# A change to a kernel

A Trainium2 kernel in Tile for eight cores. Each change is traced through the code before it is run; then its result is given, and at the end why.

## The inputs

From the reference program:

~~~python
kernel_name = 'mk_adaln_d1_jaxref_r8_f899e5'
~~~

The reference program's inputs, by name, type and shape, before any split over the cores:

~~~text
L0_attn_x: bfloat16 [8, 512, 128]
L0_attn_w_qkv: bfloat16 [384, 128]
L0_attn_w_swiglu: bfloat16 [256, 128]
L0_attn_w_out: bfloat16 [128, 128]
L0_ffn_gate_w: bfloat16 [16, 128]
L0_ffn_w1: bfloat16 [16, 128, 512]
L0_ffn_w2: bfloat16 [16, 512, 128]
L0_c: bfloat16 [8, 128]
L0_wmod: bfloat16 [128, 768]
~~~

## The kernel

This version passes the check below.

~~~python
import concourse.bass as bass
from concourse import mybir
from concourse.libnrt import PhysicalAddress
from concourse.replica_groups import get_dma_mask_from_physical, logical_to_physical_core_id
F32 = mybir.dt.float32
F32R = mybir.dt.float32r
BF = mybir.dt.bfloat16
I32 = mybir.dt.int32
I16 = mybir.dt.int16
ACT = mybir.ActivationFunctionType
OP = mybir.AluOpType
ET = mybir.EngineType
AX = mybir.AxisListType
RMS_EPS = 1.1920929e-07
LN_EPS = 1e-5
NE = 16
NG = 8
CAP = 320.0
PAD = 64.0
Z = 32
ORDER = [7, 1, 2, 3, 4, 5, 6, 0]
HS = [slice(0, 256), slice(256, 512)]
HP = [slice(0, 320), slice(320, 512)]
def input_shard_spec():
    return {
        "L0_attn_x": (("core_a", "core_b", "hbm"), None, None),
        "L0_c": (("core_a", "core_b", "hbm"), None),
    }
def kernel(tc, ins, outs):
    nc = tc.nc
    engines = {ET.PE, ET.Activation, ET.DVE, ET.Pool, ET.SP}
    with tc.tile_pool(name="s", bufs=1) as sp, tc.manual_schedule(engines=engines):
        k = {}
        with psum(tc, "p1") as pp:
            attention_and_routing(tc, nc, sp, pp, ins, k)
        with psum(tc, "p2") as pp:
            experts(tc, nc, sp, pp, k)
        with psum(tc, "p3") as pp:
            combine(tc, nc, sp, pp, k)
        gather(tc, nc, outs[0], k)
def psum(tc, name):
    return tc.tile_pool(name=name, bufs=1, space=bass.MemoryType.PSUM, reuse_waits="tile")
def bank(pp, tag, dt=F32, shape=(128, 512)):
    t = pp.tile([128, 2048 // mybir.dt.size(dt)], dt, name=tag, tag=tag)
    n = 1
    for d in shape[1:]:
        n *= d
    ap = t[:, 0:n]
    return ap.rearrange("p (a b) -> p a b", a=shape[1]) if len(shape) == 3 else ap
def ebank(pp, dt, shape):
    t = pp.tile([128, 512], dt, name="E", tag="E", bufs=2)
    n = shape[-1] * (shape[1] if len(shape) == 3 else 1)
    return t[:, 0:n].rearrange("p (a b) -> p a b", a=shape[1]) if len(shape) == 3 else t[:, 0:n]
def over_e(ap2):
    return ap2.rearrange("p (j o) -> p j o", o=1).broadcast_to([128, 4, NE])
def over_j(ap2):
    return ap2.rearrange("p (o e) -> p o e", o=1).broadcast_to([128, 4, NE])
def attention_and_routing(tc, nc, sp, pp, ins, K):
    V, S, G, T = nc.vector, nc.scalar, nc.gpsimd, nc.tensor
    x = ins["L0_attn_x"]
    def st(shape, dt, name):
        K[name] = sp.tile(shape, dt, name=name)
        return K[name]
    def ps(i, dt=F32, shape=(128, 512)):
        return bank(pp, "b%d" % i, dt, shape)
    xt = st([128, 4, 128], BF, "xt")
    nc.sync.dma_start(out=xt[:], in_=x[0, :, :].rearrange("(p j) d -> p j d", j=4))
    ccol = st([128, 1], BF, "ccol")
    S.dma_start(out=ccol[:], in_=ins["L0_c"][0, :].rearrange("(p o) -> p o", o=1))
    wq = st([128, 3, 128], BF, "wq")
    nc.sync.dma_start(out=wq[:], in_=ins["L0_attn_w_qkv"][:, :].rearrange("(a p) d -> p a d", p=128))
    wm = st([128, 768], BF, "wm")
    S.dma_start(out=wm[:], in_=ins["L0_wmod"][:, :])
    S.preload_act_table_set("natural_log_exp_and_others")
    ws = st([128, 2, 128], BF, "ws")
    nc.sync.dma_start(out=ws[:], in_=ins["L0_attn_w_swiglu"][:, :].rearrange("(a p) d -> p a d", p=128))
    wo = st([128, 128], BF, "wo")
    nc.sync.dma_start(out=wo[:], in_=ins["L0_attn_w_out"][:, :])
    gw = st([128, 128], BF, "gw")
    V.memset(gw[:], 0.0)
    nc.sync.dma_start(out=gw[:NE, :], in_=ins["L0_ffn_gate_w"][:, :])
    w1 = st([128, NE, 512], BF, "w1")
    w2 = st([128, NE, 4, 128], BF, "w2")
    for h in range(2):
        es = slice(h * 8, h * 8 + 8)
        nc.sync.dma_start(out=w1[:, es, :], in_=ins["L0_ffn_w1"][es, :, :].rearrange("e d f -> d e f"))
        nc.sync.dma_start(
            out=w2[:, es, :, :],
            in_=ins["L0_ffn_w2"][es, :, :].rearrange("e (p c) d -> p e c d", c=4),
        )
    onesf = st([128, 128], F32, "onesf")
    G.memset(onesf[:], 1.0)
    cint = st([1, 4], I32, "cint")
    for i, c in enumerate((1, 2, 512, -1)):
        G.memset(cint[:, i:i + 1], c)
    ident = st([128, 128], F32, "ident")
    G.affine_select(out=ident[:], in_=onesf[:], pattern=[[-1, 128]], channel_multiplier=1,
                    base=0, compare_op=OP.is_equal, fill=0.0)
    cst = st([128, 4], F32, "cst")
    V.memset(cst[:, 0:1], LN_EPS)
    V.memset(cst[:, 1:2], 1e-6)
    zb = st([128, 128], BF, "zb")
    V.memset(zb[:].bitcast(F32), 0.0)
    onesr = st([128, 2], F32R, "onesr")
    V.tensor_copy(out=onesr[:], in_=onesf[:, 0:2])
    identb = st([128, 128], BF, "identb")
    V.tensor_copy(out=identb[:], in_=ident[:])
    nidentb = st([128, 128], BF, "nidentb")
    V.tensor_scalar(out=nidentb[:], in0=ident[:], scalar1=-1.0, scalar2=None, op0=OP.mult)
    trs = st([128, 7, 128], F32R, "trs")
    ob = onesf[:].rearrange("p (o b) -> p o b", o=1)
    G.affine_select(out=trs[:, 0:3, :], in_=ob.broadcast_to([128, 3, 128]), pattern=[[0, 3], [1, 128]],
                    channel_multiplier=-1, base=0, compare_op=OP.is_gt, fill=0.0)
    G.affine_select(out=trs[:, 3:7, :], in_=ob.broadcast_to([128, 4, 128]), pattern=[[0, 4], [1, 128]],
                    channel_multiplier=-1, base=0, compare_op=OP.is_ge, fill=0.0)
    trsv = trs[:].rearrange("p a b -> p (a b)")
    ones128 = st([128, 128], F32, "ones128")
    G.memset(ones128[:], 1.0 / 128)
    RX = st([128, 144], F32R, "RX")
    G.tensor_copy(out=RX[:, 0:128], in_=ident[:])
    iot_i = st([128, 512], I32, "iot_i")
    G.iota(iot_i[:], pattern=[[1, 512]], base=0, channel_multiplier=0)
    iot16 = st([128, 512], I16, "iot16")
    G.tensor_copy(out=iot16[:], in_=iot_i[:])
    iotf = st([128, NE], F32, "iotf")
    G.tensor_copy(out=iotf[:], in_=iot_i[:, 0:NE])
    iop_i = st([128, 4], I32, "iop_i")
    G.iota(iop_i[:], pattern=[[128, 4]], base=0, channel_multiplier=1)
    iop = st([128, 4], F32, "iop")
    G.tensor_copy(out=iop[:], in_=iop_i[:])
    trisb = st([128, 128], BF, "trisb")
    G.tensor_copy(out=trisb[:], in_=trs[:, 0, :].bitcast(F32))
    onesb = st([128, 128], BF, "onesb")
    G.memset(onesb[:], 1.0)
    ones1r = st([1, 128], F32R, "ones1r")
    G.tensor_copy(out=ones1r[:], in_=onesf[0:1, :])
    why = "counts are clamped to the buffer sizes"
    def regs(eng_t, src, lo=0, hi=512):
        _, v = nc.values_load_multi_w_load_instructions(
            src, engines=[eng_t], min_val=lo, max_val=hi, skip_runtime_bounds_check_because=why)
        return v
    def warm(i, n):
        d = ps(i)
        for _ in range(n):
            T.matmul(d[:, 0:128], lhsT=zb[:], rhs=zb[:], start=True, stop=True)
    t1, _, _, tm1 = regs(ET.PE, cint[:], -1)
    warm(7, 16)
    xTp = ps(3, BF)
    for j in range(4):
        T.transpose(xTp[:, j * 128:(j + 1) * 128], xt[:, j, :], identb[:])
    cf = st([128, 6], F32, "cf")
    sc2 = st([128, 2], BF, "sc2")
    bs = st([128, 4, 6], F32, "bs")
    mv = st([128, 4, 2], F32, "mv")
    V.bn_stats(out=bs[:, 0, :], in_=xt[:, 0, :])
    V.tensor_scalar(out=cf[:, 0:1], in0=ccol[:], scalar1=-80.0, scalar2=None, op0=OP.max)
    for j in range(1, 4):
        V.bn_stats(out=bs[:, j, :], in_=xt[:, j, :])
    for j in range(4):
        V.bn_aggr(out=mv[:, j, :], in_=bs[:, j, :])
    xT = st([128, 512], F32R, "xT")
    S.activation(cf[:, 1:2], cf[:, 0:1], ACT.Exp, scale=-1.0)
    S.activation(cf[:, 2:3], cf[:, 1:2], ACT.Ln, bias=onesf[:, 0:1])
    S.activation(xT[:, HS[0]], xTp[:, HS[0]], ACT.Copy)
    S.activation(cf[:, 3:4], cf[:, 2:3], ACT.Exp, scale=-1.0)
    ls = st([128, 4], F32, "ls")
    S.activation(ls[:], mv[:, :, 1], ACT.Ln, bias=cst[:, 0:1])
    rstd = st([128, 4], F32, "rstd")
    S.activation(rstd[:], ls[:], ACT.Exp, scale=-0.5)
    V.tensor_tensor(out=sc2[:, 0:1], in0=ccol[:], in1=cf[:, 3:4], op=OP.mult)
    V.tensor_tensor(out=cf[:, 4:5], in0=ccol[:], in1=cf[:, 3:4], op=OP.mult)
    V.tensor_tensor(out=sc2[:, 1:2], in0=cf[:, 4:5], in1=sc2[:, 0:1], op=OP.subtract)
    xn = st([128, 4, 128], F32, "xn")
    nb1 = st([128, 4], F32, "nb1")
    V.scalar_tensor_tensor(out=nb1[:], in0=mv[:, :, 0], scalar=-1.0, in1=rstd[:], op0=OP.mult, op1=OP.mult)
    def xnorm(j):
        V.tensor_scalar(out=xn[:, j, :], in0=xt[:, j, :], scalar1=mv[:, j, 0:1], scalar2=rstd[:, j:j + 1],
                        op0=OP.subtract, op1=OP.mult)
    xnorm(0)
    G.tensor_scalar(out=xn[:, 2, :], in0=xt[:, 2, :], scalar1=mv[:, 2, 0:1], scalar2=rstd[:, 2:3],
                    op0=OP.subtract, op1=OP.mult)
    xnorm(1)
    S.activation(xn[:, 3, :], xt[:, 3, :], ACT.Identity, scale=rstd[:, 3:4], bias=nb1[:, 3:4])
    ohp = st([128, 4, 128], BF, "ohp")
    G.memset(ohp[:], 0.0)
    hp = st([128, 1024 + Z], BF, "hp")
    G.memset(hp[:].bitcast(F32), 0.0)
    eo = st([128, 1024], BF, "eo")
    G.memset(eo[:].bitcast(F32), 0.0)
    el = st([128, 512], BF, "el")
    G.memset(el[:].bitcast(F32), 0.0)
    er = st([128, 512], BF, "er")
    G.memset(er[:].bitcast(F32), 0.0)
    for i in range(4):
        eg = st([128, 1024], BF, "eg%d" % i)
        G.memset(eg[:].bitcast(F32), 0.0)
    ctab = st([128, 16], F32, "ctab")
    G.memset(ctab[:, 0:8], 1.0)
    G.memset(ctab[:, 8:16], 0.0)
    cmask = st([128, 8], F32, "cmask")
    pidv = G.partition_id()
    G.tensor_copy(out=cmask[:], in_=ctab[:, bass.ds(8 - pidv, 8)])
    allf = st([128, 8, 512], BF, "allf")
    G.memset(allf[:].bitcast(F32), 0.0)
    warm(7, 4)
    pw = ps(0, shape=(128, 3, 128))
    for a in range(3):
        T.matmul(pw[:, a, :], lhsT=wq[:, a, :], rhs=identb[:] if a else nidentb[:], start=True, stop=True)
    warm(7, 6)
    pw2 = ps(2, BF, (128, 3, 128))
    for a in range(2):
        T.transpose(pw2[:, a, :], ws[:, a, :], identb[:])
    warm(7, 1)
    pm = ps(1, shape=(128, 6, 2))
    for i in range(6):
        T.matmul(pm[:, i, :], lhsT=wm[:, i * 128:(i + 1) * 128], rhs=sc2[:], start=True, stop=True)
    T.transpose(pw2[:, 2, :], gw[:], identb[:])
    ph = [ps(4, shape=(128, 256)), ps(5, shape=(128, 256))]
    for j in (0, 1, 3, 2):
        T.transpose(ph[j // 2][:, (j % 2) * 128:(j % 2) * 128 + 128], xn[:, j, :], ident[:])
    warm(7, 6)
    a1, a2, a512, am1 = regs(ET.Activation, cint[:], -1)
    wqT = st([128, 3, 128], F32R, "wqT")
    S.activation(wqT[:], pw, ACT.Copy)
    mod = st([128, 6], F32, "mod")
    V.tensor_reduce(out=mod[:], in_=pm, axis=AX.X, op=OP.add)
    mca = st([128, 2], F32, "mca")
    V.tensor_scalar(out=mca[:], in0=mod[:, 1:5:3], scalar1=1.0, scalar2=None, op0=OP.add)
    sbr = st([128, 2], F32R, "sbr")
    G.tensor_copy(out=sbr[:], in_=mod[:, 3:4].broadcast_to([128, 2]))
    V.tensor_copy(out=xT[:, HS[1]], in_=xTp[:, HS[1]])
    hT = st([128, 512], F32R, "hT")
    S.activation(hT[:, HS[0]], ph[0], ACT.Identity, scale=mca[:, 0:1], bias=mod[:, 0:1])
    V.tensor_scalar(out=hT[:, HS[1]], in0=ph[1], scalar1=mca[:, 0:1], scalar2=mod[:, 0:1], op0=OP.mult, op1=OP.add)
    hsq = st([128, 512], F32R, "hsq")
    S.activation(hsq[:, HS[0]], hT[:, HS[0]].bitcast(F32), ACT.Square)
    V.tensor_tensor(out=hsq[:, HS[1]], in0=hT[:, HS[1]].bitcast(F32), in1=hT[:, HS[1]].bitcast(F32), op=OP.mult)
    pq = [ps(6), ps(7), ps(0), ps(1)]
    def qkv(j, a):
        return pq[j][:, a * 128:(a + 1) * 128]
    for j in range(4):
        T.matmul(pq[j][:, 0:384], lhsT=hT[:, j * 128:(j + 1) * 128],
                 rhs=wqT[:].rearrange("p a d -> p (a d)"), start=True, stop=True)
    pmh = ps(4, shape=(128, 4, 2))
    for j in range(4):
        T.matmul(pmh[:, j, :], lhsT=hsq[:, j * 128:(j + 1) * 128], rhs=onesr[:], start=True, stop=True)
    warm(3, 6)
    gsg = st([128, 2], F32, "gsg")
    gab = st([128, 2], F32, "gab")
    gg = st([128, 2], F32, "gg")
    g1 = st([128, 32], F32, "g1")
    ssk = st([128, 4], F32, "ssk")
    scr = st([128, 128], F32, "scr")
    for j in range(4):
        S.activation(scr[:], qkv(j, 1), ACT.Square, accum_out=ssk[:, j:j + 1])
    wsT = st([128, 2, 128], F32R, "wsT")
    qs = st([128, 4, 6], F32, "qs")
    qv = st([128, 4, 2], F32, "qv")
    sa = st([128, 12], F32, "sa")
    em = st([128, 4], F32, "em")
    sl = st([128, 12], F32, "sl")
    scl = st([128, 12], F32, "scl")
    V.tensor_scalar(out=gsg[:], in0=mod[:, 2:6:3], scalar1=0.0, scalar2=2.0, op0=OP.is_ge, op1=OP.mult)
    V.scalar_tensor_tensor(out=gab[:], in0=mod[:, 2:6:3], scalar=-1.0, in1=mod[:, 2:6:3], op0=OP.mult, op1=OP.max)
    V.bn_stats(out=qs[:, 0, :], in_=qkv(0, 0))
    V.tensor_scalar(out=gab[:], in0=gab[:], scalar1=0.25, scalar2=None, op0=OP.max)
    V.bn_stats(out=qs[:, 1, :], in_=qkv(1, 0))
    V.tensor_scalar(out=em[:], in0=pmh[:, :, 0], scalar1=RMS_EPS / 128, scalar2=RMS_EPS * RMS_EPS, op0=OP.mult, op1=OP.add)
    V.tensor_scalar(out=sa[:, 2:6], in0=pmh[:, :, 0], scalar1=1.0 / 128, scalar2=RMS_EPS, op0=OP.mult, op1=OP.add)
    V.scalar_tensor_tensor(out=sa[:, 0:2], in0=ssk[:, 0:2], scalar=1.0 / 128, in1=em[:, 0:2], op0=OP.mult, op1=OP.add)
    V.scalar_tensor_tensor(out=gg[:], in0=gsg[:], scalar=-1.0, in1=gab[:], op0=OP.add, op1=OP.mult)
    V.bn_stats(out=qs[:, 2, :], in_=qkv(2, 0))
    V.scalar_tensor_tensor(out=sa[:, 6:8], in0=ssk[:, 2:4], scalar=1.0 / 128, in1=em[:, 2:4], op0=OP.mult, op1=OP.add)
    V.bn_stats(out=qs[:, 3, :], in_=qkv(3, 0))
    def ln_exp(a, b, between=None):
        S.activation(sl[:, a:b], sa[:, a:b], ACT.Ln)
        if between:
            between()
        S.activation(scl[:, a:b], sl[:, a:b], ACT.Exp, scale=-0.5)
    w = st([128, 4, 128], F32R, "w")
    def exp_k(j):
        c = j if j < 2 else 4 + j
        S.activation(w[:, j, :], qkv(j, 1), ACT.Exp, scale=scl[:, c:c + 1])
    ln_exp(0, 6)
    ln_exp(6, 8, lambda: exp_k(0))
    for j in range(4):
        V.bn_aggr(out=qv[:, j, :], in_=qs[:, j, :])
    qm = st([128, 4], F32, "qm")
    V.tensor_tensor(out=qm[:], in0=qv[:, :, 0], in1=qv[:, :, 0], op=OP.mult)
    V.tensor_scalar(out=g1[:, 0:16], in0=pw2[:, 2, 0:NE], scalar1=mca[:, 1:2], scalar2=None, op0=OP.mult)
    V.tensor_tensor(out=qm[:], in0=qm[:], in1=qv[:, :, 1], op=OP.add)
    V.tensor_scalar(out=g1[:, 16:32], in0=pw2[:, 2, 0:NE], scalar1=mod[:, 3:4], scalar2=128.0, op0=OP.mult, op1=OP.mult)
    V.tensor_tensor(out=sa[:, 8:12], in0=qm[:], in1=em[:], op=OP.add)
    kv = st([128, 4, 128], F32R, "kv")
    eq = st([128, 4, 128], F32, "eq")
    wof = st([128, 128], F32, "wof")
    RH = st([128, 144], F32R, "RH")
    RG = st([128, 144], F32R, "RG")
    Gp = st([128, NE], F32, "Gp")
    lbias = st([128, NE], F32, "lbias")
    pcw = ps(5)
    pckv = ps(4)
    def cums(dst, src, j):
        T.matmul(dst, lhsT=src[:, j, :], rhs=trsv[:, (3 - j) * 128:(3 - j) * 128 + 512], start=j == 0, stop=j == 3)
    def mul_kv(j):
        V.scalar_tensor_tensor(out=kv[:, j, :], in0=qkv(j, 2), scalar=scl[:, 2 + j:3 + j],
                               in1=w[:, j, :].bitcast(F32), op0=OP.mult, op1=OP.mult)
    cw = st([128, 512], F32, "cw")
    den = st([128, 512], F32, "den")
    peq = [ps(6, shape=(128, 256)), ps(7, shape=(128, 256))]
    pg1 = ps(3, shape=(128, 32))
    def den_half(i):
        a = HS[i]
        V.scalar_tensor_tensor(out=den[:, a], in0=peq[i], scalar=1.0, in1=cw[:, a], op0=OP.add, op1=OP.mult)
    exp_k(1)
    exp_k(2)
    ln_exp(8, 12, lambda: exp_k(3))
    for j in range(4):
        mul_kv(j)
        cums(pcw, w, j)
    for j in range(4):
        S.activation(eq[:, j, :], qkv(j, 0), ACT.Exp, scale=scl[:, 8 + j:9 + j])
    S.activation(wsT[:], pw2[:, 0:2, :], ACT.Copy)
    for j in range(4):
        T.transpose(peq[j // 2][:, 128 * (j % 2):128 * (j % 2) + 128], eq[:, j, :], ident[:])
        if j == 0:
            T.matmul(pg1, lhsT=ones128[:], rhs=g1[:], start=True, stop=True)
        if j == 1:
            cums(pckv, kv, 0)
    cums(pckv, kv, 1)
    cums(pckv, kv, 2)
    cums(pckv, kv, 3)
    for a in HS:
        V.tensor_scalar(out=cw[:, a], in0=pcw[:, a], scalar1=1e-6, scalar2=None, op0=OP.add)
    den_half(0)
    V.tensor_tensor(out=Gp[:], in0=g1[:, 0:16], in1=pg1[:, 0:16], op=OP.subtract)
    den_half(1)
    V.tensor_copy(out=lbias[:], in_=pg1[:, 16:32])
    G.tensor_scalar(out=wof[:], in0=wo[:], scalar1=gg[:, 0:1], scalar2=None, op0=OP.mult)
    G.tensor_scalar(out=RH[:, 0:128], in0=ident[:], scalar1=gg[:, 0:1], scalar2=None, op0=OP.mult)
    G.tensor_copy(out=RX[:, 128:144], in_=Gp[:])
    G.tensor_scalar(out=RH[:, 128:144], in0=Gp[:], scalar1=gg[:, 0:1], scalar2=None, op0=OP.mult)
    for i in range(2):
        gl = st([128, 4, 512], BF, "gl%d" % i)
        G.memset(gl[:].rearrange("p a b -> p (a b)").bitcast(F32), 0.0)
    lnd = st([128, 512], F32, "lnd")
    rden = st([128, 512], F32, "rden")
    yT = st([128, 512], F32R, "yT")
    sg = st([128, 512], F32, "sg")
    gT = st([128, 512], F32R, "gT")
    for i, a in enumerate(HS):
        S.activation(lnd[:, a], den[:, a], ACT.Ln)
    S.activation(rden[:], lnd[:], ACT.Exp, scale=-1.0)
    S.preload_act_table_set("silu_and_others")
    px = [ps(0, shape=(128, 2, 144)), ps(1, shape=(128, 2, 144))]
    def add_px(t, r, first):
        for j in range(4):
            T.matmul(px[j // 2][:, j % 2, :], lhsT=t[:, j * 128:(j + 1) * 128], rhs=r[:],
                     start=first and j % 2 == 0, stop=False, skip_group_check=True)
    pwo = ps(2, shape=(128, 272))
    T.transpose(pwo[:, 0:128], wof[:], ident[:])
    T.matmul(pwo[:, 144:272], lhsT=mca[:, 1:2].broadcast_to([128, 128]), rhs=ident[:], start=True, stop=True)
    T.matmul(pwo[:, 128:144], lhsT=wof[:], rhs=Gp[:], start=True, stop=True)
    add_px(xT, RX, True)
    pg = [ps(6, shape=(128, 256)), ps(7, shape=(128, 256))]
    pu = [ps(3, shape=(128, 256)), ps(5, shape=(128, 256))]
    for i, a in enumerate(HS):
        V.tensor_tensor(out=yT[:, a], in0=pckv[:, a], in1=rden[:, a], op=OP.mult)
        T.matmul(pg[i], lhsT=wsT[:, 1, :], rhs=yT[:, a], start=True, stop=True)
        T.matmul(pu[i], lhsT=wsT[:, 0, :], rhs=yT[:, a], start=True, stop=True)
    add_px(hT, RH, False)
    warm(4, 6)
    V.tensor_copy(out=RG[:], in_=pwo[:, 0:144])
    mcB = st([128, 128], F32, "mcB")
    V.tensor_copy(out=mcB[:], in_=pwo[:, 144:272])
    for i, a in enumerate(HS):
        S.activation(sg[:, a], pg[i], ACT.Silu)
        V.tensor_tensor(out=gT[:, a], in0=pu[i], in1=sg[:, a], op=OP.mult)
        for j in (2 * i, 2 * i + 1):
            T.matmul(px[i][:, j % 2, :], lhsT=gT[:, j * 128:(j + 1) * 128], rhs=RG[:], start=False, stop=True,
                     skip_group_check=True)
    S.preload_act_table_set("natural_log_exp_and_others")
    warm(2, 30)
    x1 = st([128, 4, 128], F32, "x1")
    bs2 = st([128, 4, 6], F32, "bs2")
    mv2 = st([128, 4, 2], F32, "mv2")
    ls2 = st([128, 4], F32, "ls2")
    rs2 = st([128, 4], F32, "rs2")
    lg = st([128, 4, NE], F32, "lg")
    m8 = st([128, 4, 8], F32, "m8")
    ix = st([128, 4, 8], mybir.dt.uint32, "ix")
    nb = st([128, 4], F32, "nb")
    xnf = st([128, 4, 128], F32, "xnf")
    xnb = st([128, 4, 128], BF, "xnb")
    for js in ((0, 1), (2, 3)):
        sl2 = slice(js[0], js[1] + 1)
        for j in js:
            V.bn_stats(out=bs2[:, j, :], in_=px[j // 2][:, j % 2, 0:128])
        for j in js:
            V.bn_aggr(out=mv2[:, j, :], in_=bs2[:, j, :])
        S.activation(ls2[:, sl2], mv2[:, sl2, 1], ACT.Ln, bias=cst[:, 0:1])
        S.activation(rs2[:, sl2], ls2[:, sl2], ACT.Exp, scale=-0.5)
    for js in ((0, 1), (2, 3)):
        sl2 = slice(js[0], js[1] + 1)
        for j in js:
            V.scalar_tensor_tensor(out=lg[:, j, :], in0=px[j // 2][:, j % 2, 128:144], scalar=rs2[:, j:j + 1],
                                   in1=lbias[:], op0=OP.mult, op1=OP.add)
        V.scalar_tensor_tensor(out=nb[:, sl2], in0=mv2[:, sl2, 0], scalar=-1.0, in1=rs2[:, sl2],
                               op0=OP.mult, op1=OP.mult)
        for j in js:
            V.max(out=m8[:, j, :], in_=lg[:, j, :])
        for j in js:
            V.max_index(out=ix[:, j, :], in_max=m8[:, j, :], in_values=lg[:, j, :])
            S.activation(xnf[:, j, :], px[j // 2][:, j % 2, 0:128], ACT.Identity, scale=rs2[:, j:j + 1],
                         bias=nb[:, j:j + 1])
            G.tensor_tensor(out=xnb[:, j, :], in0=xnf[:, j, :], in1=mcB[:], op=OP.mult)
    for a in range(2):
        S.activation(x1[:, a * 2:a * 2 + 2, :], px[a][:, :, 0:128], ACT.Copy)
    oh = ohp[:, :, 0:NE]
    gt = st([128, 4, NE], BF, "gt")
    V.tensor_tensor(out=oh, in0=over_j(iotf[:]), in1=over_e(ix[:, :, 0]), op=OP.is_equal)
    V.tensor_tensor(out=gt[:], in0=over_j(iotf[:]), in1=over_e(ix[:, :, 0]), op=OP.is_gt)
    zl = st([128, 4, NE], F32, "zl")
    V.tensor_tensor(out=zl[:], in0=lg[:], in1=over_e(m8[:, :, 0]), op=OP.subtract)
    ez = st([128, 4, NE], F32, "ez")
    S.activation(ez[:], zl[:], ACT.Exp)
    phd = [ps(6, shape=(128, 320)), ps(7, shape=(128, 192))]
    for h in range(2):
        T.matmul(phd[h], lhsT=RX[:, 0:128], rhs=sbr[:, 0:1].broadcast_to([128, 320 - 128 * h]), start=True, stop=False,
                 skip_group_check=True)
    pr = ps(2, shape=(128, 4, NE))
    for j in range(4):
        T.matmul(pr, lhsT=trisb[:], rhs=over_j(ohp[:, j, 0:NE]), start=j == 0, stop=False, skip_group_check=True)
    for s in range(1, 4):
        T.matmul(pr[:, s:4, :], lhsT=identb[:], rhs=ohp[:, 0:4 - s, 0:NE], start=False, stop=False,
                 skip_group_check=True)
    for j in range(4):
        T.matmul(pr, lhsT=onesb[:], rhs=over_j(gt[:, j, :]), start=False, stop=j == 3, skip_group_check=True)
    pc = ps(3, shape=(128, 48))
    for j in range(4):
        T.matmul(pc[:, 0:16], lhsT=onesb[:], rhs=ohp[:, j, 0:NE], start=j == 0, stop=j == 3)
    for j in range(4):
        T.matmul(pc[:, 16:32], lhsT=onesb[:], rhs=gt[:, j, :], start=j == 0, stop=j == 3)
    for j in range(4):
        T.matmul(pc[:, 32:46], lhsT=onesb[:], rhs=ohp[:, j, 0:14], start=j == 0, stop=j == 3)
    for j in range(4):
        T.matmul(pc[:, 46:48], lhsT=onesb[:], rhs=ohp[:, j, 15:13:-1], start=j == 0, stop=j == 3)
    tmp = st([128, 4, NE], F32, "tmp")
    slot = st([128, 4], F32R, "slot")
    def rank(j):
        with nc.allow_low_precision(reason="slots are whole numbers below 512"):
            V.tensor_tensor_reduce(out=tmp[:, j, :], in0=pr[:, j, :], in1=ohp[:, j, 0:NE], scale=1.0, scalar=0.0,
                                   op0=OP.mult, op1=OP.add, accum_out=slot[:, j:j + 1])
    rows = st([128, 48], F32, "rows")
    psr = ps(5)
    def slot_row(j):
        T.matmul(psr[:, j * 128:(j + 1) * 128], lhsT=slot[:, j:j + 1].broadcast_to([128, 128]), rhs=RX[:, 0:128],
                 start=True, stop=True)
    M = [st([128, 512], BF, "M%d" % j) for j in range(4)]
    def onehot(j):
        V.tensor_scalar(out=M[j][:], in0=iot16[:], scalar1=slot[:, j:j + 1].bitcast(F32), scalar2=None, op0=OP.is_equal)
    def place(j):
        for h in range(2):
            T.matmul(phd[h], lhsT=xnb[:, j, :], rhs=M[j][:, HP[h]], start=False, stop=j == 3, skip_group_check=True)
    S.activation(rows[:], pc, ACT.Copy)
    S.preload_act_table_set("gelu_apprx_tanh_and_others")
    rank(0)
    rank(1)
    slot_row(0)
    slot_row(1)
    onehot(0)
    place(0)
    rank(2)
    onehot(1)
    place(1)
    rank(3)
    onehot(2)
    place(2)
    onehot(3)
    place(3)
    slot_row(2)
    slot_row(3)
    vN = st([1, 24], I32, "vN")
    vZ = st([1, 2], I32, "vZ")
    vS = st([1, 8], I32, "vS")
    vD = st([1, 16], I32, "vD")
    ra = st([1, 2, 8], F32, "ra")
    ce, co, be = rows[0:1, 32:48:2], rows[0:1, 33:48:2], rows[0:1, 16:32:2]
    G.tensor_scalar(out=ra[:, 0, 1:7], in0=rows[0:1, 34:46:2], scalar1=0.0, scalar2=float(Z), op0=OP.is_equal, op1=OP.mult)
    G.tensor_scalar(out=ra[:, 0, 0:1], in0=rows[0:1, 18:19], scalar1=0.0, scalar2=float(Z), op0=OP.is_equal, op1=OP.mult)
    G.tensor_scalar(out=ra[:, 0, 7:8], in0=rows[0:1, 30:31], scalar1=512.0, scalar2=float(Z), op0=OP.is_equal, op1=OP.mult)
    G.tensor_scalar(out=vZ[:], in0=rows[0:1, 32:47:14], scalar1=0.0, scalar2=None, op0=OP.is_equal)
    vz = regs(ET.Pool, vZ[:], 0, 1)
    def pick(name, e):
        for i, wx in ((1, w1[:]), (2, w2[:].rearrange("p e c d -> p e (c d)"))):
            t = st([128, 1, 512], BF, "%s%d" % (name, i))
            G.tensor_copy(out=t[:], in_=wx[:, bass.ds(e, 1), :])
    pick("wr", 15 - vz[1])
    V.tensor_tensor(out=ra[:, 1, :], in0=ce, in1=ra[:, 0, :], op=OP.add)
    V.scalar_tensor_tensor(out=vS[:], in0=be, scalar=float(Z), in1=ra[:, 0, :], op0=OP.add, op1=OP.subtract)
    V.scalar_tensor_tensor(out=vN[:, 16:24], in0=co, scalar=CAP, in1=ra[:, 1, :], op0=OP.min, op1=OP.add)
    V.tensor_scalar(out=vN[:, 0:8], in0=ra[:, 1, :], scalar1=1.0, scalar2=CAP, op0=OP.max, op1=OP.min)
    V.tensor_scalar(out=vN[:, 8:16], in0=vN[:, 16:24], scalar1=PAD, scalar2=None, op0=OP.max)
    srow = st([128, 512], I16, "srow")
    nv = regs(ET.PE, vN[:, 0:16], 1)
    def pe_shapes(rs):
        T.move_shape([T.shape_register(r) for r in rs],
                     [[(t1 if r < 16 else tm1, nv[r if r < 16 else r - 16]), (t1, t1), (t1, t1), (t1, t1)] for r in rs])
    K["pe_shapes"] = pe_shapes
    pe_shapes((7, 15, 23, 31))
    S.activation(hp[:, Z:Z + 320], phd[0], ACT.Copy)
    S.activation(srow[:], psr, ACT.Copy)
    av = regs(ET.Activation, vN[:, 16:24], 1)
    wide = ((a512, a2), (a1, a1), (a1, a1))
    flat = ((a1, a1), (a1, a1), (a1, a1))
    for rs in ((7, 31, 1, 2), (3, 4, 5, 6), (0, 9, 10, 11), (12, 13, 14, 8)):
        S.move_shape([S.shape_register(r) for r in rs],
                     [[(am1 if r == 31 else a1, av[r % 8]), *(wide if r < 8 else flat)] for r in rs])
    S.move_shape([S.shape_register(15)], [[(a1, av[7]), *flat]])
    V.tensor_copy(out=hp[:, Z + 320:Z + 512], in_=phd[1])
    K["src"] = regs(ET.DVE, vS[:])
    gb7 = st([128, 1], F32, "gb7")
    ev = st([128, 8, NE], F32, "ev")
    with tc.collective(replica_groups=[list(range(8))], shared_outs=[ev[:]], sems=1) as cc:
        (recv,) = cc.sems
        cc.remote_dma_broadcast_einops(ev[:], rows[:, 0:16], remote_sem=recv, repeat="R p f -> S p R f")
        cc.wait_inc(recv, 16, acquire=[ev[:]])
    gm = st([128, 8, NE], F32, "gm")
    K["gate_counts"] = lambda: V.tensor_tensor(out=gm[:], in0=ev[:], in1=cmask[:].rearrange("p (b o) -> p b o", o=1).broadcast_to([128, 8, NE]),
                    op=OP.mult)
    for g in ORDER[1:3]:
        dispatch_copy(nc.vector, K, st, g)
    V.tensor_copy(out=vD[:, 0:8], in_=be)
    V.tensor_copy(out=vD[:, 8:16], in_=ra[:, 0, :])
    V.tensor_scalar(out=gb7[:], in0=rows[:, 30:31], scalar1=512.0, scalar2=gg[:, 1:2], op0=OP.is_lt, op1=OP.mult)
    for g in ORDER[3:5]:
        dispatch_copy(nc.vector, K, st, g)
    dz = regs(ET.DVE, vD[:])
    K["dst"], K["z"] = dz[0:8], dz[8:16]
    K["src"] = regs(ET.Pool, vS[:])
    for g in ORDER[5:]:
        dispatch_copy(nc.gpsimd, K, st, g)
    pick("wl", vz[0])
def dispatch_copy(eng, K, st, g):
    hb = st([128, 512], BF, "hb%d" % g)
    eng.tensor_copy(out=hb[:], in_=K["hp"][:, bass.ds(K["src"][g], 512)])
PICKED = {0: "wl", 15: "wr"}
def members(g):
    return ((14, 15), (15, 7)) if g == 7 else ((2 * g + 1, 8 + g), (2 * g, g))
def experts(tc, nc, sp, pp, K):
    V, S, G, T = nc.vector, nc.scalar, nc.gpsimd, nc.tensor
    w1, w2, gg, oh = K["w1"], K["w2"], K["gg"], K["ohp"][:, :, 0:NE]
    def st(shape, dt, name):
        K[name] = sp.tile(shape, dt, name=name)
        return K[name]
    def mm1(g):
        hb = K["hb%d" % g][:] if g < 7 else K["hp"][:, Z + 511:Z - 1:-1]
        gl = K["gl%d" % (ORDER.index(g) % 2)]
        for half in range(2):
            pg = pp.tile([128, 2, 512], F32, name="H", tag="H", bufs=3)
            for c in range(2):
                fc = half * 2 + c
                for e, r in members(g):
                    sr = T.shape_register(r)
                    wx = K[PICKED[e] + "1"][:, 0, fc::4] if e in PICKED else w1[:, e, fc::4]
                    T.matmul(pg[:, c, :].shape_from_register(sr), lhsT=wx,
                             rhs=hb.shape_from_register(T.shape_register(r + 16) if g == 7 else sr), start=True, stop=True,
                             skip_group_check=True)
            sr = S.shape_register(g)
            S.activation(gl[:, half * 2:half * 2 + 2, :].shape_from_register(sr), pg[:].shape_from_register(sr),
                         ACT.Gelu_apprx_tanh)
        return gl
    def mm2(g, gl):
        pe = pp.tile([128, 512], F32, name="E", tag="E", bufs=2)
        for e, r in members(g):
            sr = T.shape_register(r)
            for fc in range(4):
                wx = K[PICKED[e] + "2"][:, 0, fc * 128:fc * 128 + 128] if e in PICKED else w2[:, e, fc, :]
                T.matmul(pe[:].shape_from_register(sr), lhsT=wx,
                         rhs=gl[:, fc, :].shape_from_register(sr), start=fc == 0, stop=fc == 3,
                         skip_group_check=True)
        return pe
    def evict(g, pe):
        sr = S.shape_register(8 + g)
        if not g:
            S.activation(K["el"][:].shape_from_register(sr), pe[:].shape_from_register(sr), ACT.Copy, scale=gg[:, 1:2])
            return
        if g == 7:
            S.activation(K["er"][:, 511::-1].shape_from_register(S.shape_register(31)), pe[:].shape_from_register(sr), ACT.Copy,
                         scale=K["gb7"][:, 0:1])
            return
        eg = K["eg%d" % (3 if g == 6 else g % 3)]
        S.activation(eg[:, 0:512].shape_from_register(sr), pe[:].shape_from_register(sr), ACT.Copy)
        V.tensor_scalar(out=K["eo"][:, bass.ds(K["dst"][g], 512)], in0=eg[:, bass.ds(K["z"][g], 512)],
                        scalar1=gg[:, 1:2], scalar2=None, op0=OP.mult)
    Mt = [st([128, 512], BF, "Mt%d" % c) for c in range(4)]
    sm = st([128, 4], F32, "sm")
    gr = st([128, NE], F32, "gr")
    thr = st([128, NE], F32, "thr")
    tt = st([128, 4, NE], F32, "tt")
    tht = st([128, 4], F32, "tht")
    keep = st([128, 4], F32, "keep")
    wt = st([128, 4], F32, "wt")
    def rowhot(c, eng):
        eng.tensor_scalar(out=Mt[c][:], in0=K["srow"][:], scalar1=K["iop"][:, c:c + 1], scalar2=None, op0=OP.is_equal)
    rowhot(3, G)
    def side(i):
        if i < 3:
            rowhot(i, V)
        if i == 0:
            V.tensor_reduce(out=sm[:], in_=K["ez"][:], axis=AX.X, op=OP.add)
            V.reciprocal(out=sm[:], in_=sm[:])
        if i == 3:
            K["gate_counts"]()
        if i == 4:
            V.tensor_reduce(out=gr[:], in_=K["gm"][:].rearrange("p b e -> p e b"), axis=AX.X, op=OP.add)
        if i == 5:
            V.scalar_tensor_tensor(out=thr[:], in0=K["rows"][:, 16:32], scalar=CAP, in1=gr[:], op0=OP.add, op1=OP.subtract)
        if i == 6:
            V.tensor_tensor(out=tt[:], in0=oh, in1=over_j(thr[:]), op=OP.mult)
        if i == 7:
            V.tensor_reduce(out=tht[:], in_=tt[:], axis=AX.X, op=OP.add)
            V.tensor_tensor(out=keep[:], in0=K["slot"][:].bitcast(F32), in1=tht[:], op=OP.is_lt)
            V.tensor_tensor(out=wt[:], in0=sm[:], in1=keep[:], op=OP.mult)
    prev = mm1(ORDER[0])
    K["pe_shapes"]((1, 9, 2, 10))
    for i, g in enumerate(ORDER):
        nxt = mm1(ORDER[i + 1]) if i + 1 < NG else None
        if i == 0:
            for rs in ((3, 11, 4, 12), (5, 13, 6, 14), (0, 8)):
                K["pe_shapes"](rs)
        pe = mm2(g, prev)
        side(i)
        evict(g, pe)
        prev = nxt
def combine(tc, nc, sp, pp, K):
    V, S, T = nc.vector, nc.scalar, nc.tensor
    pt = [bank(pp, "t%d" % c, F32, (128, 128)) for c in range(4)]
    py = [bank(pp, "y%d" % j, F32, (128, 128)) for j in range(4)]
    eot = sp.tile([128, 4, 128], BF, name="eot")
    for e in ("er", "eo", "el"):
        for c in range(4):
            T.matmul(pt[c], lhsT=K[e][:, c * 128:(c + 1) * 128], rhs=K["identb"][:], start=e == "er", stop=e == "el",
                     skip_group_check=True)
    for c in range(4):
        if c % 2:
            S.activation(eot[:, c, :], pt[c], ACT.Copy)
        else:
            V.tensor_copy(out=eot[:, c, :], in_=pt[c])
    for j in range(4):
        for c in (0, 1, 3, 2):
            T.matmul(py[j], lhsT=K["Mt%d" % c][:, j * 128:(j + 1) * 128], rhs=eot[:, c, :], start=c == 0, stop=c == 2,
                     skip_group_check=True)
    fin = sp.tile([128, 4, 128], BF, name="fin")
    for j in range(4):
        V.scalar_tensor_tensor(out=fin[:, j, :], in0=py[j], scalar=K["wt"][:, j:j + 1], in1=K["x1"][:, j, :],
                               op0=OP.mult, op1=OP.add)
    K["fin"] = fin
def gather(tc, nc, out, K):
    allf, fin = K["allf"], K["fin"]
    outv = out[:, :, :].rearrange("b (p j) d -> p b (j d)", j=4)
    finv = fin[:].rearrange("p j d -> p (j d)")
    with tc.collective(replica_groups=[list(range(8))], shared_outs=[allf[:]], sems=7) as cc:
        for arm in tc.SwitchCoreId([ET.Pool, ET.SP, ET.Activation], n=128):
            rank = arm.logical % 8
            phys = [logical_to_physical_core_id(arm.logical - rank + r) for r in range(8)]
            to = phys[0]
            pa = PhysicalAddress.from_phys(to)
            if not rank:
                nc.scalar.dma_start(out=outv[:, 0, :], in_=finv)
                cc.wait_entry_barrier(synchronizes=[])
                for r in nearest_first(phys):
                    n = get_dma_mask_from_physical(phys[r], to).bit_count()
                    cc.wait_inc(cc.sems[r - 1], 2 * n, acquire=[allf[:, r, :]])
                    q = nc.sync if (phys[r] ^ to) & 1 else nc.scalar
                    q.dma_start(out=outv[:, r, :], in_=allf[:, r, :])
            else:
                for a in HS:
                    cc.remote_dma(allf[:, rank, a], finv[:, a], remote_sem=cc.sems[rank - 1], pid=pa.pnc,
                                  routing_id=pa.rid, dma_engine_mask=get_dma_mask_from_physical(int(arm) % 128, to))
def nearest_first(phys):
    def key(r):
        d = (phys[r] // 2 - phys[0] // 2) % 4
        odd = (phys[r] ^ phys[0]) & 1
        return min(d, 4 - d), d == (3 if odd else 1)
    return sorted(range(1, 8), key=key)
~~~

## The check

Each version is built for the chip and then run in the instruction-level simulator with its race detector on. The run must end, and the outputs must be finite and agree with the reference within bounds. A version can fail by a data race, a semaphore race, a deadlock, NaN or inf, wrong values, a read of memory that it has not written, or a refusal by the build. The simulator fills memory that was never written with NaN and refuses most reads of bytes that still belong to an earlier tile. Tile gives a tile its slot at its first write; tiles of one tag take their slots in the order in which the code first writes them, while other ready work may be reordered; a deadlock over slots is found when the kernel is built.

## Change 1, to the kernel above

~~~diff
--- before.py
+++ after.py
@@ -176,10 +176,10 @@
     def xnorm(j):
         V.tensor_scalar(out=xn[:, j, :], in0=xt[:, j, :], scalar1=mv[:, j, 0:1], scalar2=rstd[:, j:j + 1],
                         op0=OP.subtract, op1=OP.mult)
+    mod = st([128, 6], F32, "mod")
     xnorm(0)
     G.tensor_scalar(out=xn[:, 2, :], in0=xt[:, 2, :], scalar1=mv[:, 2, 0:1], scalar2=rstd[:, 2:3],
                     op0=OP.subtract, op1=OP.mult)
-    xnorm(1)
     S.activation(xn[:, 3, :], xt[:, 3, :], ACT.Identity, scale=rstd[:, 3:4], bias=nb1[:, 3:4])
     ohp = st([128, 4, 128], BF, "ohp")
     G.memset(ohp[:], 0.0)
@@ -206,24 +206,23 @@
     pw = ps(0, shape=(128, 3, 128))
     for a in range(3):
         T.matmul(pw[:, a, :], lhsT=wq[:, a, :], rhs=identb[:] if a else nidentb[:], start=True, stop=True)
-    warm(7, 6)
+    warm(7, 4)
+    pm = ps(1, shape=(128, 6, 2))
+    for i in range(6):
+        T.matmul(pm[:, i, :], lhsT=wm[:, i * 128:(i + 1) * 128], rhs=sc2[:], start=True, stop=True)
     pw2 = ps(2, BF, (128, 3, 128))
     for a in range(2):
         T.transpose(pw2[:, a, :], ws[:, a, :], identb[:])
-    warm(7, 1)
-    pm = ps(1, shape=(128, 6, 2))
-    for i in range(6):
-        T.matmul(pm[:, i, :], lhsT=wm[:, i * 128:(i + 1) * 128], rhs=sc2[:], start=True, stop=True)
-    T.transpose(pw2[:, 2, :], gw[:], identb[:])
     ph = [ps(4, shape=(128, 256)), ps(5, shape=(128, 256))]
     for j in (0, 1, 3, 2):
         T.transpose(ph[j // 2][:, (j % 2) * 128:(j % 2) * 128 + 128], xn[:, j, :], ident[:])
+    T.transpose(pw2[:, 2, :], gw[:], identb[:])
     warm(7, 6)
     a1, a2, a512, am1 = regs(ET.Activation, cint[:], -1)
     wqT = st([128, 3, 128], F32R, "wqT")
     S.activation(wqT[:], pw, ACT.Copy)
-    mod = st([128, 6], F32, "mod")
     V.tensor_reduce(out=mod[:], in_=pm, axis=AX.X, op=OP.add)
+    xnorm(1)
     mca = st([128, 2], F32, "mca")
     V.tensor_scalar(out=mca[:], in0=mod[:, 1:5:3], scalar1=1.0, scalar2=None, op0=OP.add)
     sbr = st([128, 2], F32R, "sbr")
@@ -350,7 +349,8 @@
     gT = st([128, 512], F32R, "gT")
     for i, a in enumerate(HS):
         S.activation(lnd[:, a], den[:, a], ACT.Ln)
-    S.activation(rden[:], lnd[:], ACT.Exp, scale=-1.0)
+    for i, a in enumerate(HS):
+        S.activation(rden[:, a], lnd[:, a], ACT.Exp, scale=-1.0)
     S.preload_act_table_set("silu_and_others")
     px = [ps(0, shape=(128, 2, 144)), ps(1, shape=(128, 2, 144))]
     def add_px(t, r, first):
~~~

### Trace

1. The diff, in order.
- Hunk 1: the allocation `mod = st([128, 6], F32, "mod")` moves up before `xnorm(0)`; `xnorm(1)` (VectorE write of `xn[:, 1, :]`) is removed from its place.
- Hunk 2, TensorE order: `warm(7, 6)` becomes `warm(7, 4)`, `warm(7, 1)` goes, the `pm` matmuls (bank tag b1) come before `pw2` (b2), and the `gw` transpose goes after the four `xn` transposes.
- Hunk 2, VectorE: `xnorm(1)` now follows `V.tensor_reduce(out=mod[:], in_=pm, ...)`.
- Hunk 3: the `rden` Exp on `[128, 512]` is split into two halves over `HS`.

2. `mod` allocation. The name, shape and pool stay; `sp` has bufs=1 and each `st` has its own tag. The first write remains the `tensor_reduce`; all readers (`mca`, `sbr`, `hT`, `gsg`) come later. The allocation emits no instruction, and a slot is given at first write, so no space total changes.

3. `xnorm(1)` after the reduce: who reads `xn[:, 1, :]`, and where? The reader is `T.transpose(ph[j // 2][...], xn[:, j, :], ident[:])` with j in (0, 1, 3, 2). In the code text that transpose now stands before `xnorm(1)`, which stands after `S.activation(wqT[:], pw, ACT.Copy)` and the `tensor_reduce`. The tracer records dependencies in the order of the Python calls.

4. Is there any earlier write of `xn[:, 1, :]`? `xn = st([128, 4, 128], F32, "xn")` has no memset. Writers before the transposes: `xnorm(0)` fills j=0, `G.tensor_scalar` fills j=2, `S.activation` fills j=3. Slice 1 is written by `xnorm(1)` alone. Could program order across engines be irrelevant, with VectorE simply running first? Dependencies come from the access history at each call: the transpose of j=1 finds no writer of slice 1, so it gets no read-after-write edge. `xnorm(1)`, called later, finds a read of those bytes and gets a write-after-read edge on the transpose. VectorE therefore waits for TensorE to finish the read. This is not a race: the order is fixed, and it is the wrong one.

5. What does the transpose read? For j=1, `xn[:, 1, :]`, 128 fp32 per partition at byte offset 512 of the tile, is never written by then. The tile has its slot from the write of slice 0, so the bytes belong to `xn` but hold the simulator's NaN fill. Reading them is a read of memory never written. Even if the read itself were let through, a transpose by matmul would carry NaN into `ph[0][:, 128:256]`, then `hT[:, 128:256]`, then q, k, v. The first event is the unwritten read on TensorE; NaN is its consequence.

6. Is there a cycle? The reduce reads `pm`, written by matmuls before the transposes; `xnorm(1)` waits for the transpose, which waits on nothing from VectorE after it. No deadlock arises, so the run reaches the read.

7. TensorE order. `pm` in b1 needs `wm` and `sc2`, both written earlier. `pw2` in b2 takes three transposes: a=0, 1, then `gw` after the `ph` transposes in banks b4 and b5. All are separate column ranges, so nothing is overwritten; a transpose of 2-byte elements clears bank bits and overwrites, as the Trainium skill's PSUM page says, and nothing accumulates in b2. Its readers, `g1` and the `wsT` copy, are later in text. The `warm` counts only alter filler on b7, whose data nobody reads. Bank tags b1, b2, b4, b5 keep their sequence of users: b1 `pm` before `pq[3]`, b2 `pw2` before `pwo`. Only the relative order between tags moves.

8. `rden` split. The first half reads `lnd[:, 0:256]`, the second `lnd[:, 256:512]`, both written by the Ln loop; each half writes its own columns. `yT[:, a]` reads `rden[:, a]` afterwards. Both halves stand before the silu table preload, so the Exp still runs under the set that holds it. This closes.

9. Weighing. One fault is certain on every schedule: the j=1 transpose reads `xn[:, 1, :]` before its only writer. It could be reported as an unwritten read or as NaN; the simulator's fill is NaN, so the label depends on whether the run stops on the read or on the NaN value. The bytes lie inside a tile that owns its slot and were simply never written, and the simulator marks such memory by NaN. The cause is the never-written read, yet the visible form may be the NaN. The forecast is a failure at that transpose, named by its cause.

Verdict before the run: it reads memory that it has not written, or goes out of bounds (chance of passing: 3 in 100).

### Result

The version produced NaN or inf.

~~~text
concourse.bass_interp.WorkerFailure: Worker process crashed during simulation: 1 (exit code 1), 2 (exit code 1), 3 (exit code 1), 4 (exit code 1), 5 (exit code 1), 6 (exit code 1), 7 (exit code 1), 8 (exit code 1)
Worker 1 raised bass_rust.NonfiniteError: b4_281 has 16384 nan elements, 50%
(The other workers' errors are in this exception's `raised`, and on stderr.)
~~~

## Trying a fix

Step 5 found it. In "b4_281 has 16384 nan elements, 50%", 16384 is 128 by 128, the j=1 block, and 50% is its share of the 128 by 256 of `ph[0]` on tag b4. `xnorm(1)` must precede the transposes; moving the reduce with it keeps the change's VectorE order.

~~~diff
--- before.py
+++ after.py
@@ -211,4 +211,6 @@
     for i in range(6):
         T.matmul(pm[:, i, :], lhsT=wm[:, i * 128:(i + 1) * 128], rhs=sc2[:], start=True, stop=True)
+    V.tensor_reduce(out=mod[:], in_=pm, axis=AX.X, op=OP.add)
+    xnorm(1)
     pw2 = ps(2, BF, (128, 3, 128))
     for a in range(2):
@@ -222,6 +224,4 @@
     wqT = st([128, 3, 128], F32R, "wqT")
     S.activation(wqT[:], pw, ACT.Copy)
-    V.tensor_reduce(out=mod[:], in_=pm, axis=AX.X, op=OP.add)
-    xnorm(1)
     mca = st([128, 2], F32, "mca")
     V.tensor_scalar(out=mca[:], in0=mod[:, 1:5:3], scalar1=1.0, scalar2=None, op0=OP.add)
~~~

The j=1 transpose now finds `xnorm(1)` as its earlier writer and waits for it. VectorE still runs the reduce first; that waits only for the six `pm` matmuls, which stand ahead of the transposes on TensorE and need `sc2`, written before, so no cycle forms. No tile or space total changes, and `mod` is written before all its readers. The remaining risk is a second fault hidden behind the NaN, in the reordered transposes or the `rden` split; both trace clean. Chance of passing: 95 in 100.

The patched version passed the check.

The run confirms that `xnorm(1)` ahead of the transposes is enough for the check; the patched version was not run on a chip. The patch cures the fault and keeps the change's other moves, though no run tested each alone. It gives up transposing j=1 before the reduce: that transpose, and 3 and 2 queued behind it, now follow `xnorm(1)`, which follows the reduce of `pm`. `xnorm(1)` could instead return to its old place, which drops the order the change wanted.

## Why change 1 failed

The case turns on the order of the Python calls: a read gets its read-after-write edges from the writers traced before it. The rule shows in the code because `xn` gets no memset and `xnorm(1)` alone writes slice 1. Before the change `xnorm(1)` stood ahead of the four transposes.

On a chip (not run) the fault is harmful as well: the transpose reads whatever SBUF held, and `hT`, q, k and v are built from it, with no NaN fill to reveal it.

The trace in hindsight. Steps 3 to 5 decided it and hold. The closing choice of step 9, a failure "named by its cause", put the never-written read ahead of NaN, while the run reported NaN in b4; the doubt that step 9 left between the two is settled that way. Step 9 also put the failure "at that transpose", which the message does not bear out: 50% fits an access to all 128 by 256 of `ph[0]`, as the first `hT` activation reads it, while the j=1 transpose writes only its own 128 by 128 block. The patched version keeps the TensorE reorder and the `rden` split and passes, which agrees with steps 7 and 8. Step 2's reader list "(`mca`, `sbr`, `hT`, `gsg`)" is not all: `gab` and `g1` also read `mod`, likewise later.

To carry over. When a producer is moved later in a Tile kernel, or a reader earlier, find every reader of those bytes and check that the writer still precedes it in Python order, even on another engine, because a reader traced first gets no dependency on it.
